# A change to a kernel

A Trainium2 kernel in Tile for eight cores. Each change is traced through the code before it is run; then its result is given, and at the end why.

## The inputs

From the reference program:

~~~python
kernel_name = 'mk_adaln_d1_jaxref_r4_58890e'
_drawn_inputs = setup_float32
def setup_float32(seed: int=0):
    np.random.seed(seed)
    _w = jnp.asarray
    def _L0_attn_setup():
        import jax, jax.numpy as jnp
        import numpy as np
        B, T, EMB, HEADS = (4, 512, 256, 16)
        CHUNK = EMB // HEADS
        key = jax.random.key(0)
        kx, kq, kk, kv, ku = jax.random.split(key, 5)
        s = CHUNK ** (-0.5)
        return {'x': jax.random.normal(kx, (B, T, EMB), jnp.float32), 'Wq': jax.random.normal(kq, (CHUNK, CHUNK), jnp.float32) * s, 'Wk': jax.random.normal(kk, (CHUNK, CHUNK), jnp.float32) * s, 'Wv': jax.random.normal(kv, (CHUNK, CHUNK), jnp.float32) * s, 'Wu': jax.random.normal(ku, (EMB, EMB), jnp.float32) * EMB ** (-0.5), 'bu': jnp.zeros((EMB,), jnp.float32)}
    _L0_attn_in = _L0_attn_setup()
    def _L0_ffn_setup():
        import jax, jax.numpy as jnp
        import numpy as np
        E = 16
        K = 4
        NG = 4
        TG = 2
        SCALE = 2.5
        NORM_TOPK = True
        H = 256
        I = 128
        SH_I = I * 2
        B, S = (2, 512)
        key = jax.random.key(0)
        ks = jax.random.split(key, 9)
        def w(k, shape, fan_in):
            return jax.random.normal(k, shape, jnp.float32) * (1.0 / np.sqrt(fan_in))
        return {'hidden_states': jax.random.normal(ks[0], (B, S, H), jnp.float32), 'gate_w': w(ks[1], (E, H), H), 'gate_bias': jnp.zeros((E,), jnp.float32), 'Wg': w(ks[2], (E, I, H), H), 'Wu': w(ks[3], (E, I, H), H), 'Wd': w(ks[4], (E, H, I), I), 'Ws_g': w(ks[5], (SH_I, H), H), 'Ws_u': w(ks[6], (SH_I, H), H), 'Ws_d': w(ks[7], (H, SH_I), SH_I)}
    _L0_ffn_in = _L0_ffn_setup()
    _L0_c = _w((lambda *s: np.random.randn(*s).astype(np.float32) * 0.05)(1, 256))
    _L0_wmod = _w((lambda *s: np.random.randn(*s).astype(np.float32) * 0.05)(256, 6 * 256) * 256 ** (-0.5))
    _d = {'L0_attn_x': _L0_attn_in['x'], 'L0_attn_Wq': _L0_attn_in['Wq'], 'L0_attn_Wk': _L0_attn_in['Wk'], 'L0_attn_Wv': _L0_attn_in['Wv'], 'L0_attn_Wu': _L0_attn_in['Wu'], 'L0_attn_bu': _L0_attn_in['bu'], 'L0_ffn_gate_w': _L0_ffn_in['gate_w'], 'L0_ffn_gate_bias': _L0_ffn_in['gate_bias'], 'L0_ffn_Wg': _L0_ffn_in['Wg'], 'L0_ffn_Wu': _L0_ffn_in['Wu'], 'L0_ffn_Wd': _L0_ffn_in['Wd'], 'L0_ffn_Ws_g': _L0_ffn_in['Ws_g'], 'L0_ffn_Ws_u': _L0_ffn_in['Ws_u'], 'L0_ffn_Ws_d': _L0_ffn_in['Ws_d'], 'L0_c': _L0_c, 'L0_wmod': _L0_wmod}
    _x0 = _d['L0_attn_x']
    _d['L0_attn_x'] = jax.random.normal(jax.random.fold_in(jax.random.key(0), 1), (1, 4096, 256), dtype=_x0.dtype)
    del _x0
    return _d
def setup_float32(seed=0):
    import zlib
    import numpy as np
    out = dict(_drawn_inputs(seed))
    spreads = {'L0_attn_bu': (0.0, 0.1), 'L0_ffn_gate_bias': (0.0, 0.1)}
    factors = {}
    for name, (base, spread) in spreads.items():
        noise = np.random.default_rng([zlib.crc32(name.encode()), seed]).standard_normal(out[name].shape)
        drawn = base * np.exp(spread * noise) if base else spread * noise
        out[name] = jnp.asarray(drawn.astype(out[name].dtype))
    for name, factor in factors.items():
        out[name] = (out[name] * factor).astype(out[name].dtype)
    return out
def setup_inputs():
    return {k: jnp.asarray(v).astype(jnp.bfloat16) for k, v in setup_float32(0).items()}
~~~

## The kernel

This version passes the check below. Parts that the changes do not touch are left out, as marked.

~~~python
import numpy as np
import ml_dtypes
from concourse import mybir, bass
from concourse.libnrt import (
    PhysicalAddress,
    get_dma_mask_from_physical,
    logical_to_physical_core_id,
)
ACT = mybir.ActivationFunctionType
ALU = mybir.AluOpType
AX = mybir.AxisListType
F32 = mybir.dt.float32
BF = mybir.dt.bfloat16
I32 = mybir.dt.int32
PE = mybir.EngineType.PE
POOL = mybir.EngineType.Pool
T, D, H, C = 4096, 256, 16, 16
NB = 32
NQ = 512
# ... lines 20 to 23 left out
def _consts():
    ident = np.eye(128, dtype=np.float32)
    bm = np.zeros((128, 8, 32), np.float32)
    for p in range(128):
        bm[p, p // 16, :16] = 1.0
    rep = np.zeros((128, 128), np.float32)
# ... lines 30 to 32 left out
    sel = np.zeros((128, 16, 128), np.float32)
# ... lines 34 to 43 left out
        m[r] = (p <= 8 * q + r).astype(np.float32)
    return m.astype(ml_dtypes.bfloat16)
def kernel(tc, ins, outs):
    nc = tc.nc
    V, S, G, P, SP = nc.vector, nc.scalar, nc.gpsimd, nc.tensor, nc.sync
    x = ins["L0_attn_x"]
    out = outs[0]
    cb_d = nc.inline_tensor(_consts(), name="cbf")
# ... lines 52 to 66 stand in the diff
        tc.psum_pool(name="psb", bufs=1) as psb,
        tc.psum_pool(name="psv", bufs=1) as psv,
    ):
        ALL = {PE, POOL, mybir.EngineType.Activation, mybir.EngineType.DVE, mybir.EngineType.SP}
        def tile_a():
            return psa.tile([128, 4, 512], F32, name="scA")
        def tile_b():
            return psb.tile([128, 3, 512], F32, name="scB")
        def tile_v():
            return psv.tile([128, 512], F32, name="pv")
        pieces = [[0, 15, 16, 17], [12, 13, 14], [18, 19, 20], [9, 10, 11], [21, 22, 23], [6, 7, 8], [24, 25, 26],
                  [3, 4, 5], [27, 28, 29], [1, 2], [30, 31]]
        batches = [[0], [1, 2], [3, 4], [5, 6], [7, 8], [9, 10]]
        where = {}
        for pi, pc in enumerate(pieces):
# ... lines 82 to 108 stand in the diff
                if pi == 0:
                    t = cst.tile([128, 4, D], BF, name="xp0")
                    SP.dma_start(out=t[:, 0, :], in_=x[0, 0:128, :])
                    SP.dma_start(out=t[:, 1:4, :], in_=x[0, 15 * 128 : 18 * 128, :].rearrange("(b p) d -> p b d", p=128))
                else:
                    t = xpool.tile([128, 3, D], BF, name="xp")
                    SP.dma_start(
                        out=t[:, 0 : len(pc), :],
                        in_=x[0, pc[0] * 128 : (pc[-1] + 1) * 128, :].rearrange("(b p) d -> p b d", p=128),
# ... lines 118 to 127 stand in the diff
                if pi < 5:
                    if pi == 0:
                        ka = cst.tile([128, 8192], BF, name="KA")
                        ko = 0
                    KT[pi] = ka[:, ko : ko + 512 * len(pc)].rearrange("p (b g t) -> p b g t", g=4, t=128)
                    ko += 512 * len(pc)
                else:
                    KT[pi] = cst.tile([128, len(pc), 4, 128], BF, name=f"K{pi}")[:]
# ... lines 136 to 140 left out
            one11 = cst.tile([1, 128], BF, name="one11")
# ... lines 142 to 144 left out
            S.activation(out=warm[:], in_=warm[:], func=ACT.Exp)
            wkr = cst.tile([16, 2, 8, 32], BF, name="wkr")
            G.memset(wkr[:], 0.0)
            ql = cst.tile([128, 2, 8, 32], BF, name="ql")
            G.memset(ql[:], 0.0)
            wqr = cst.tile([16, 8, 16], BF, name="wqr")
            G.tensor_copy(out=wqr[:], in_=bc(wqkv[:, 0, :].unsqueeze(1), [16, 8, 16]))
            G.tensor_scalar(out=wkr[:, 0, :, 0:16], in0=bc(wqkv[:, 1, :].unsqueeze(1), [16, 8, 16]), scalar1=1.0 / 16, scalar2=None, op0=ALU.mult)
# ... lines 153 to 182 stand in the diff
            for k in range(2):
                P.matmul(pv0[:, k * 128 : (k + 1) * 128], lhsT=scb[:, k * 128 : (k + 1) * 128], rhs=one11[:], start=True, stop=True, skip_group_check=True)
            P.matmul(pv0[:, 256:512], lhsT=wqr[:].rearrange("p h c -> p (h c)"), rhs=wkr[:, 0].rearrange("p h c -> p (h c)"), start=True, stop=True, skip_group_check=True)
            cT = cst.tile([128, 2, 128], BF, name="cT")
            S.copy(out=cT[:], in_=pv0[:, 0:256].rearrange("p (k m) -> p k m", k=2))
            for j in range(4):
                for k in range(2):
# ... lines 190 to 297 stand in the diff
                for n, sn, dst in (("Wg", "Ws_g", wgT), ("Wu", "Ws_u", wuT)):
                    SP.dma_start_transpose(
                        out=dst[:, :, 0:16, :].rearrange("p k e i -> p k (e i)"),
                        in_=ins["L0_ffn_" + n].rearrange("e i h -> (e i) h"))
                    SP.dma_start_transpose(
                        out=dst[:, :, 16:18, :].rearrange("p k e i -> p k (e i)"), in_=ins["L0_ffn_" + sn][:, :])
                SP.dma_start_transpose(
                    out=wdT[:, 0:16, :].rearrange("p e d -> p (e d)").unsqueeze(1), in_=ins["L0_ffn_Wd"].rearrange("e h i -> (e h) i"))
                SP.dma_start_transpose(out=wdT[:, 16:18, :], in_=ins["L0_ffn_Ws_d"][:, :])
# ... lines 307 to 317 stand in the diff
                V.tensor_scalar(out=ab[:], in0=src, scalar1=-1.0, scalar2=None, op0=ALU.mult)
                V.tensor_tensor(out=ab[:], in0=src, in1=ab[:], op=ALU.max)
# ... lines 320 to 359 stand in the diff
                    V.tensor_copy(out=vl[:, k, 16:17], in_=uc[:, k : k + 1])
                V.memset(oh[:], 0.0)
                V.memset(oh[:, 16:17], 1.0)
            def fold_wuv(gs):
                pm = tile_b()
                for i, g in enumerate(gs):
                    P.matmul(pm[:, i, 0:256], lhsT=vl[:, g // 2, (g % 2) * 128 : (g % 2) * 128 + 128], rhs=wu_T[:, g // 2, :], start=True, stop=(g != 0))
                    if g == 0:
                        P.matmul(pm[:, i, 0:256], lhsT=oh[:], rhs=bu[:], start=False, stop=True)
                for i, g in enumerate(gs):
                    V.tensor_tensor(out=wuv[:, g, :], in0=pm[:, i, 0:256], in1=gaB[:], op=ALU.mult)
            def gb_diag():
# ... lines 372 to 374 left out
            def fold_wd(j):
                V.tensor_tensor(
                    out=wdT[:, 2 * j : 2 * j + 2, :], in0=wdT[:, 2 * j : 2 * j + 2, :],
                    in1=bc(gbB[:].unsqueeze(1), [128, 2, D]), op=ALU.mult)
# ... lines 379 to 388 left out
            chunks = [(g, kind, ch) for g in range(4) for kind, ch in gch]
            nch = len(gch)
# ... lines 391 to 429 left out
            def emit_pv(ci, pt, acc):
                g, kind, ch = chunks[ci]
                last = ci % nch == nch - 1
                for u in range(2):
                    for j, (s, hh) in enumerate(ch):
# ... lines 435 to 438 left out
                        nb_ = NQ - 16 * b
                        pi, jj = where[b]
                        P.matmul(
                            acc[32 * hh : 32 * hh + 32, 16 * b : NQ],
                            lhsT=VP[pi][:, jj, 4 * g + hh, :],
                            rhs=pt[:, j, off : off + nb_],
                            start=(b == 0), stop=last, tile_position=(0, 32 * hh), skip_group_check=True,
# ... lines 446 to 476 stand in the diff
                    scs[ci + 2] = emit_qk(ci + 2)
                emit_pv(ci, pt, acc)
                if ci % nch == nch - 1:
                    finish_group(acc)
            S.activation(out=warm[:], in_=warm[:], func=ACT.Silu)
            x1 = cst.tile([128, 4, D], F32, name="x1")
# ... lines 483 to 506 stand in the diff
            lg = tr_tile(F32)
            for t in range(4):
                for k in range(2):
                    P.matmul(lg[:, t * 16 : t * 16 + 16], lhsT=hT[:, k, t * 128 : (t + 1) * 128], rhs=gwT[:, k, :], start=(k == 0), stop=(k == 1), skip_group_check=True)
            sg = wk.tile([128, 4, 16], F32, name="sg")
            S.activation(out=sg[:], in_=lg[:, 0:64].rearrange("p (t e) -> p t e", t=4), func=ACT.Tanh, scale=0.5)
            V.tensor_scalar(out=sg[:], in0=sg[:], scalar1=0.5, scalar2=0.5, op0=ALU.mult, op1=ALU.add)
            sf = wk.tile([128, 4, 16], F32, name="sf")
# ... lines 515 to 556 left out
            V.tensor_reduce(out=sm[:], in_=cwt[:], axis=AX.X, op=ALU.add)
            V.tensor_scalar(out=sm[:], in0=sm[:], scalar1=1e-20, scalar2=None, op0=ALU.add)
            V.reciprocal(out=sm[:], in_=sm[:])
            cwb = wk.tile([128, 4, 16], BF, name="cwb")
            V.scalar_tensor_tensor(out=cwb[:], in0=cwt[:], scalar=2.5, in1=bc(sm[:], [128, 4, 16]), op0=ALU.mult, op1=ALU.mult)
            cwT_ps = tr_tile()
            for t in range(4):
# ... lines 564 to 619 stand in the diff
~~~

## The check

Each version is built for the chip and then run in the instruction-level simulator with its race detector on. The run must end, and the outputs must be finite and agree with the reference within bounds. A version can fail by a data race, a semaphore race, a deadlock, NaN or inf, wrong values, a read of memory that it has not written, or a refusal by the build. The simulator fills memory that was never written with NaN and refuses most reads of bytes that still belong to an earlier tile. Tile gives a tile its slot at its first write; tiles of one tag take their slots in the order in which the code first writes them, while other ready work may be reordered; a deadlock over slots is found when the kernel is built.

## Change 1, to the kernel above

~~~diff
--- before.py
+++ after.py
@@ -52,15 +52,14 @@
     mk_d = nc.inline_tensor(_masks(), name="cmask")
     def bc(ap, shape):
         return ap.to_broadcast(shape)
-    pid = SP.partition_id()
     with (
         tc.sbuf_pool(name="cst", bufs=1) as cst,
         tc.sbuf_pool(name="wk", bufs=2) as wk,
-        tc.sbuf_pool(name="wst", bufs=7) as wst,
+        tc.sbuf_pool(name="wst", bufs=24) as wst,
         tc.sbuf_pool(name="ppa", bufs=3) as ppa,
         tc.sbuf_pool(name="ppb", bufs=2) as ppb,
         tc.sbuf_pool(name="w1", bufs=1) as w1,
-        tc.sbuf_pool(name="xpool", bufs=5) as xpool,
+        tc.sbuf_pool(name="xpool", bufs=10) as xpool,
         tc.sbuf_pool(name="qpool", bufs=8) as qpool,
         tc.sbuf_pool(name="hpool", bufs=1) as hpool,
         tc.psum_pool(name="psa", bufs=1) as psa,
@@ -82,27 +81,6 @@
             for j, b in enumerate(pc):
                 where[b] = (pi, j)
         with tc.manual_schedule(engines=ALL):
-            crow = cst.tile([1, 256], BF, name="crow")
-            S.dma_start(out=crow[:], in_=ins["L0_c"][:, :])
-            xq = cst.tile([128, 4, D], BF, name="xq")
-            SP.dma_start(
-                out=xq[:],
-                in_=x.rearrange("o (t p r) d -> (o r) p t d", r=8, p=128)[bass.ds(pid, 1)].rearrange(
-                    "o p t d -> (o p) t d"
-                ),
-            )
-            wmod = cst.tile([128, 2, 1536], BF, name="wmod")
-            wm = ins["L0_wmod"].rearrange("(k p) n -> p k n", p=128)
-            S.dma_start(out=wmod[:, :, 0:512], in_=wm[:, :, 0:512])
-            wqkv = cst.tile([16, 3, 16], BF, name="wqkv")
-            for i, n in enumerate(["L0_attn_Wq", "L0_attn_Wk", "L0_attn_Wv"]):
-                G.dma_start(out=wqkv[:, i, :], in_=ins[n][:, :])
-            cw = cst.tile([128, 512 + 2048], BF, name="cw")
-            S.dma_start(out=cw[:, 0:512], in_=cb_d[:, 0:512])
-            ident = cw[:, 0:128]
-            bm = cw[:, 128:384]
-            rep = cw[:, 384:512]
-            sel = cw[:, 512:2560].rearrange("p (e m) -> p e m", e=16)
             xp = {}
             def load_piece(pi):
                 pc = pieces[pi]
@@ -118,10 +96,35 @@
                     )
                 xp[pi] = t
             load_piece(0)
+            crow = cst.tile([1, 256], BF, name="crow")
+            S.dma_start(out=crow[:], in_=ins["L0_c"][:, :])
+            wmod = cst.tile([128, 2, 1536], BF, name="wmod")
+            wm = ins["L0_wmod"].rearrange("(k p) n -> p k n", p=128)
+            S.dma_start(out=wmod[:, :, 0:512], in_=wm[:, :, 0:512])
+            wqkv = cst.tile([16, 3, 16], BF, name="wqkv")
+            for i, n in enumerate(["L0_attn_Wq", "L0_attn_Wk", "L0_attn_Wv"]):
+                G.dma_start(out=wqkv[:, i, :], in_=ins[n][:, :])
+            cw = cst.tile([128, 512 + 2048], BF, name="cw")
+            S.dma_start(out=cw[:, 0:512], in_=cb_d[:, 0:512])
+            ident = cw[:, 0:128]
+            bm = cw[:, 128:384]
+            rep = cw[:, 384:512]
+            sel = cw[:, 512:2560].rearrange("p (e m) -> p e m", e=16)
+            pid = SP.partition_id()
+            xq = cst.tile([128, 4, D], BF, name="xq")
+            SP.dma_start(
+                out=xq[:],
+                in_=x.rearrange("o (t p r) d -> (o r) p t d", r=8, p=128)[bass.ds(pid, 1)].rearrange(
+                    "o p t d -> (o p) t d"
+                ),
+            )
             load_piece(1)
             load_piece(2)
+            SP.dma_start(out=wmod[:, :, 512:1536], in_=wm[:, :, 512:1536])
             mask = cst.tile([128, 16], BF, name="mask")
             SP.dma_start(out=mask[:], in_=mk_d[bass.ds(pid, 1)].rearrange("o p m -> (o p) m"))
+            for pi in range(3, 11):
+                load_piece(pi)
             VP, KT = {}, {}
             for pi, pc in enumerate(pieces):
                 VP[pi] = cst.tile([128, len(pc), 16, 32], BF, name=f"V{pi}")
@@ -153,30 +156,55 @@
             G.tensor_copy(out=wkr[:, 1, :, 0:16], in_=bc(wqkv[:, 2, :].unsqueeze(1), [16, 8, 16]))
             for pi in (1, 2):
                 fill_v(G, pi)
-            def rstd_of(st, n, eng):
-                s, d, v, y, t, r, nb = (wst.tile([128, 8], F32, name="ln")[:, 0:n] for _ in range(7))
-                eng.tensor_tensor(out=d, in0=st[:, :, 1], in1=st[:, :, 4], op=ALU.subtract)
-                eng.tensor_tensor(out=v, in0=st[:, :, 2], in1=st[:, :, 5], op=ALU.add)
-                eng.tensor_tensor(out=s, in0=st[:, :, 1], in1=st[:, :, 4], op=ALU.add)
-                eng.tensor_scalar(out=v, in0=v, scalar1=1.0 / 256, scalar2=1e-5, op0=ALU.mult, op1=ALU.add)
-                eng.scalar_tensor_tensor(out=d, in0=d, scalar=0.25, in1=d, op0=ALU.mult, op1=ALU.mult)
-                eng.tensor_tensor(out=v, in0=v, in1=d, op=ALU.add)
-                eng.tensor_scalar(
-                    out=y.bitcast(I32), in0=v.bitcast(I32), scalar1=-0.5, scalar2=1597463007.0, op0=ALU.mult, op1=ALU.add
-                )
-                for it in range(2):
-                    dst = r if it == 1 else y
-                    eng.scalar_tensor_tensor(out=t, in0=y, scalar=-0.5, in1=y, op0=ALU.mult, op1=ALU.mult)
-                    eng.tensor_tensor(out=t, in0=t, in1=v, op=ALU.mult)
-                    eng.scalar_tensor_tensor(out=dst, in0=t, scalar=1.5, in1=y, op0=ALU.add, op1=ALU.mult)
-                eng.scalar_tensor_tensor(out=nb, in0=s, scalar=-0.5, in1=r, op0=ALU.mult, op1=ALU.mult)
-                return r, nb
+            gbias = cst.tile([1, 16], BF, name="gbias")
+            G.dma_start(out=gbias[:], in_=ins["L0_ffn_gate_bias"][None, :])
+            def ln_chain(st, n, want_nb=False):
+                def nt():
+                    return wst.tile([128, 8], F32, name="ln")[:, 0:n]
+                R = {}
+                d, v, sm_, w, y, yk, t = (nt() for _ in range(7))
+                R["mean"], R["r"] = nt(), nt()
+                fs = [
+                    lambda: V.tensor_tensor(out=d, in0=st[:, :, 1], in1=st[:, :, 4], op=ALU.subtract),
+                    lambda: V.tensor_tensor(out=v, in0=st[:, :, 2], in1=st[:, :, 5], op=ALU.add),
+                    lambda: V.scalar_tensor_tensor(out=d, in0=d, scalar=64.0, in1=d, op0=ALU.mult, op1=ALU.mult),
+                    lambda: V.tensor_tensor(out=sm_, in0=st[:, :, 1], in1=st[:, :, 4], op=ALU.add),
+                    lambda: V.scalar_tensor_tensor(out=w, in0=d, scalar=256 * 1e-5, in1=v, op0=ALU.add, op1=ALU.add),
+                    lambda: V.tensor_scalar(out=R["mean"], in0=sm_, scalar1=0.5, scalar2=None, op0=ALU.mult),
+                    lambda: V.tensor_scalar(
+                        out=y.bitcast(I32), in0=w.bitcast(I32), scalar1=-0.5, scalar2=1597463007.0, op0=ALU.mult, op1=ALU.add),
+                    lambda: V.tensor_tensor(out=t, in0=y, in1=y, op=ALU.mult),
+                    lambda: V.tensor_scalar(out=yk, in0=y, scalar1=-5.0, scalar2=None, op0=ALU.mult),
+                    lambda: V.tensor_tensor(out=w, in0=t, in1=w, op=ALU.mult),
+                    lambda: V.scalar_tensor_tensor(out=t, in0=w, scalar=-4.2, in1=w, op0=ALU.add, op1=ALU.mult),
+                    lambda: V.scalar_tensor_tensor(out=t, in0=t, scalar=7.0, in1=w, op0=ALU.add, op1=ALU.mult),
+                    lambda: V.scalar_tensor_tensor(out=R["r"], in0=t, scalar=-7.0, in1=yk, op0=ALU.add, op1=ALU.mult),
+                ]
+                if want_nb:
+                    R["nb"] = nt()
+                    fs.append(lambda: V.scalar_tensor_tensor(
+                        out=R["nb"], in0=sm_, scalar=-0.5, in1=R["r"], op0=ALU.mult, op1=ALU.mult))
+                return fs, R
+            def weave(main, fill, at):
+                for i, f in enumerate(main):
+                    f()
+                    if i in at and fill:
+                        fill.pop(0)()
+                while fill:
+                    fill.pop(0)()
             th = w1.tile([1, 256], F32, name="th")
             S.activation(out=th[:], in_=crow[:], func=ACT.Tanh, scale=0.5)
             sc_c = w1.tile([1, 256], F32, name="sc_c")
             scb = w1.tile([1, 256], BF, name="scb")
+            st = wk.tile([128, 8, 6], F32, name="st_k")
+            V.bn_stats(out=st[:, 4, :], in_=xp[0][:, 0, :])
             V.scalar_tensor_tensor(out=sc_c[:], in0=th[:], scalar=1.0, in1=crow[:], op0=ALU.add, op1=ALU.mult)
+            V.bn_stats(out=st[:, 5, :], in_=xp[0][:, 1, :])
             V.tensor_scalar(out=scb[:], in0=sc_c[:], scalar1=0.5, scalar2=None, op0=ALU.mult)
+            for j in range(2, 4):
+                V.bn_stats(out=st[:, 4 + j, :], in_=xp[0][:, j, :])
+            for t in range(4):
+                V.bn_stats(out=st[:, t, :], in_=xq[:, t, :])
             pa = tile_a()
             pb = tile_b()
             pv0 = tile_v()
@@ -190,108 +218,125 @@
                     P.matmul(pb[:, 0, j : j + 1], lhsT=wmod[:, k, 128 * j : 128 * j + 128], rhs=cT[:, k, 0:1], start=(k == 0), stop=(k == 1))
             for k in range(2):
                 P.matmul(pb[:, 1, 0:512], lhsT=cT[:, k, :], rhs=wmod[:, k, 0:512], start=(k == 0), stop=(k == 1))
-            st = wk.tile([128, 8, 6], F32, name="st_k")
-            for t in range(4):
-                V.bn_stats(out=st[:, t, :], in_=xq[:, t, :])
             bmA = cst.tile([128, 8, 16], BF, name="bmA")
-            V.tensor_tensor(
-                out=bmA[:], in0=pv0[:, 256:512].rearrange("p (h c) -> p h c", h=8)[:, :, 0:16],
-                in1=bm.rearrange("p (h c) -> p h c", h=8)[:, :, 0:16], op=ALU.mult)
-            for j in range(4):
-                V.bn_stats(out=st[:, 4 + j, :], in_=xp[0][:, j, :])
-            rq, nq_ = rstd_of(st, 8, V)
             mcol = cst.tile([128, 8], F32, name="mcol")
-            V.tensor_copy(out=mcol[:, 0:2], in_=pb[:, 0, 0:2])
-            V.tensor_scalar(out=mcol[:, 2:4], in0=pb[:, 0, 2:4], scalar1=1.0, scalar2=None, op0=ALU.add)
+            ch_, R0 = ln_chain(st, 8, want_nb=True)
+            weave(ch_, [
+                lambda: V.tensor_tensor(
+                    out=bmA[:], in0=pv0[:, 256:512].rearrange("p (h c) -> p h c", h=8)[:, :, 0:16],
+                    in1=bm.rearrange("p (h c) -> p h c", h=8)[:, :, 0:16], op=ALU.mult),
+                lambda: V.tensor_copy(out=mcol[:, 0:2], in_=pb[:, 0, 0:2]),
+                lambda: V.tensor_scalar(out=mcol[:, 2:4], in0=pb[:, 0, 2:4], scalar1=1.0, scalar2=None, op0=ALU.add),
+            ], (6, 9, 10))
+            rq, mq, nq_ = R0["r"], R0["mean"], R0["nb"]
             zq = w1.tile([128, 4, D], BF, name="zq")
-            def v_write(eng, pi, j, r, nb):
+            def v_write(eng, pi, j, r, mean, nb=None):
                 o = VP[pi][:, j, :, 0:16]
                 i_ = xp[pi][:, j, :].rearrange("p (h c) -> p h c", h=16)
                 if eng is S:
                     S.activation(out=o, in_=i_, func=ACT.Identity, scale=r, bias=nb)
                 else:
-                    eng.tensor_scalar(out=o, in0=i_, scalar1=r, scalar2=nb, op0=ALU.mult, op1=ALU.add)
+                    eng.tensor_scalar(out=o, in0=i_, scalar1=mean, scalar2=r, op0=ALU.subtract, op1=ALU.mult)
             def k_dma(pi):
-                n = len(pieces[pi])
                 SP.dma_start_transpose(
                     out=KT[pi].rearrange("p b g t -> p (b g) t"), in_=VP[pi][:].rearrange("p b h c -> p (b h c)"))
-            for t in range(4):
-                V.tensor_scalar(out=zq[:, t, :], in0=xq[:, t, :], scalar1=rq[:, t : t + 1], scalar2=nq_[:, t : t + 1], op0=ALU.mult, op1=ALU.add)
-                v_write(S, 0, t, rq[:, 4 + t : 5 + t], nq_[:, 4 + t : 5 + t])
+            for t, eng in ((0, S), (1, G), (2, S), (3, G)):
+                v_write(eng, 0, t, rq[:, 4 + t : 5 + t], mq[:, 4 + t : 5 + t], nq_[:, 4 + t : 5 + t])
             k_dma(0)
+            zt = pa[:, 0:2, :].rearrange("p a b -> p (a b)").bitcast(BF)
+            zqT = hpool.tile([128, 2, NQ], BF, name="hT")
+            def zq_half(k):
+                for t in range(4):
+                    c = slice(k * 128, (k + 1) * 128)
+                    V.tensor_scalar(out=zq[:, t, c], in0=xq[:, t, c], scalar1=mq[:, t : t + 1], scalar2=rq[:, t : t + 1], op0=ALU.subtract, op1=ALU.mult)
+                    P.transpose(zt[:, k * 1024 + t * 128 : k * 1024 + (t + 1) * 128], zq[:, t, c], ident)
+            zq_half(0)
             V.scalar_tensor_tensor(
                 out=ql[:, :, :, 0:16],
                 in0=pb[:, 1, 256:512].rearrange("p (k h c) -> p k h c", k=2, h=8), scalar=1.0,
                 in1=bc(bmA[:].unsqueeze(1), [128, 2, 8, 16]), op0=ALU.add, op1=ALU.mult)
-            zt = pa[:, 0:2, :].rearrange("p a b -> p (a b)").bitcast(BF)
-            zqT = hpool.tile([128, 2, NQ], BF, name="hT")
+            V.tensor_scalar(out=zqT[:, 0, :], in0=zt[:, 0:512], scalar1=mcol[:, 2:3], scalar2=mcol[:, 0:1], op0=ALU.mult, op1=ALU.add)
+            Q = [qpool.tile([128, NQ], BF, name="Q") for _ in range(4)]
+            def q_mm(g, dst):
+                P.matmul(dst, lhsT=ql[:, g // 2].rearrange("p h c -> p (h c)")[:, (g % 2) * 128 : (g % 2) * 128 + 128], rhs=zqT[:, g // 2, :], start=True, stop=True)
+            q_mm(0, pa[:, 2, :])
+            V.tensor_copy(out=Q[0][:], in_=pa[:, 2, :])
+            zq_half(1)
+            S.activation(out=zqT[:, 1, :], in_=zt[:, 1024:1536], func=ACT.Identity, scale=mcol[:, 3:4], bias=mcol[:, 1:2])
+            modr = cst.tile([128, 1536], F32, name="modr")
+            rvr = cst.tile([128, 256], F32, name="rvr")
+            gbiasB = cst.tile([128, 16], F32, name="gbiasB")
+            S.copy(out=modr[:, 0:512], in_=pb[:, 1, :])
             for k in range(2):
-                for t in range(4):
-                    P.transpose(zt[:, k * 1024 + t * 128 : k * 1024 + (t + 1) * 128], zq[:, t, k * 128 : (k + 1) * 128], ident)
-            V.tensor_scalar(out=zqT[:, 0, :], in0=zt[:, 0:512], scalar1=mcol[:, 2:3], scalar2=mcol[:, 0:1], op0=ALU.mult, op1=ALU.add)
-            S.activation(out=zqT[:, 1, :], in_=zt[:, 1024:1536], func=ACT.Identity, scale=mcol[:, 3:4], bias=mcol[:, 1:2])
-            Q = []
-            for g in range(4):
-                dst = (pa[:, 2, :], pa[:, 3, :], pb[:, 2, :], pv0[:])[g]
-                P.matmul(dst, lhsT=ql[:, g // 2].rearrange("p h c -> p (h c)")[:, (g % 2) * 128 : (g % 2) * 128 + 128], rhs=zqT[:, g // 2, :], start=True, stop=True)
-                qt = qpool.tile([128, NQ], BF, name="Q")
-                if g % 2 == 0:
-                    V.tensor_copy(out=qt[:], in_=dst)
-                else:
-                    S.copy(out=qt[:], in_=dst)
-                Q.append(qt)
-            def prep_batch(bi):
-                fs = []
-                st_ = {}
-                def stats():
-                    st_["s"] = wk.tile([128, 8, 6], F32, name="st_k")
-                col = 0
-                cols = []
-                for pi in batches[bi]:
-                    for j in range(len(pieces[pi])):
-                        cols.append((pi, j, col))
-                        col += 1
-                n = col
-                for i, (pi, j, c) in enumerate(cols):
-                    def f(i=i, pi=pi, j=j, c=c):
-                        if i == 0:
-                            stats()
-                        V.bn_stats(out=st_["s"][:, c, :], in_=xp[pi][:, j, :])
-                    fs.append(f)
-                def newton():
-                    st_["r"] = rstd_of(st_["s"][:, 0:n, :], n, V)
-                fs.append(newton)
-                for pi, j, c in cols:
-                    def f(pi=pi, j=j, c=c):
-                        r, nb = st_["r"]
-                        v_write(V, pi, j, r[:, c : c + 1], nb[:, c : c + 1])
-                        if j == len(pieces[pi]) - 1:
+                P.matmul(pb[:, 2, :], lhsT=cT[:, k, :], rhs=wmod[:, k, 512:1024], start=(k == 0), stop=(k == 1))
+            for j in range(4):
+                for k in range(2):
+                    c0 = 768 + 128 * j
+                    P.matmul(pv0[:, j : j + 1], lhsT=wmod[:, k, c0 : c0 + 128], rhs=cT[:, k, 0:1], start=(k == 0), stop=(k == 1), skip_group_check=True)
+            P.matmul(pv0[:, 16:32], lhsT=one11[:], rhs=gbias[:], start=True, stop=True, skip_group_check=True)
+            P.matmul(pv0[:, 256:512], lhsT=rep[0:16, :], rhs=wkr[:, 1].rearrange("p h c -> p (h c)"), start=True, stop=True, skip_group_check=True)
+            S.copy(out=modr[:, 512:1024], in_=pb[:, 2, :])
+            S.copy(out=mcol[:, 4:8], in_=pv0[:, 0:4])
+            S.copy(out=gbiasB[:], in_=pv0[:, 16:32])
+            S.copy(out=rvr[:], in_=pv0[:, 256:512])
+            ready = {0}
+            def prep_lists(bi):
+                cols = [(pi, j) for pi in batches[bi] for j in range(len(pieces[pi]))]
+                n = len(cols)
+                stt = wk.tile([128, 8, 6], F32, name="st_k")
+                stats = [
+                    (lambda c=c, pi=pi, j=j: V.bn_stats(out=stt[:, c, :], in_=xp[pi][:, j, :])) for c, (pi, j) in enumerate(cols)
+                ]
+                chain, R = ln_chain(stt[:, 0:n, :], n)
+                writes = []
+                for c, (pi, j) in enumerate(cols):
+                    def f(c=c, pi=pi, j=j):
+                        last = j == len(pieces[pi]) - 1
+                        v_write(G if j == 1 else V, pi, j, R["r"][:, c : c + 1], R["mean"][:, c : c + 1])
+                        if last:
                             k_dma(pi)
                             ready.add(pi)
-                            if pi + 4 < len(pieces) :
-                                load_piece(pi + 4)
-                    fs.append(f)
-                return fs
-            ready = {0}
-            load_piece(3)
-            load_piece(4)
-            for f in prep_batch(1):
-                f()
+                    writes.append(f)
+                return stats, chain, writes
+            def prep_all():
+                stats, chain, writes = prep_lists(1)
+                for f in stats:
+                    f()
+                    yield
+                for bi in range(1, 6):
+                    nxt = prep_lists(bi + 1) if bi < 5 else ([], [], [])
+                    fill = list(nxt[0])
+                    for i, f in enumerate(chain):
+                        f()
+                        if i in (5, 6, 8, 9, 10, 11) and fill:
+                            fill.pop(0)()
+                            yield
+                    while fill:
+                        fill.pop(0)()
+                        yield
+                    for f in writes:
+                        f()
+                        yield
+                    stats, chain, writes = nxt
+            prep = prep_all()
+            for _ in range(6):
+                next(prep)
             for pi in range(3, 11):
                 fill_v(G, pi)
-            pend_prep = [f for bi in range(2, 6) for f in prep_batch(bi)]
             wu_T = cst.tile([128, 2, D], BF, name="wu_T")
             bu = cst.tile([1, D], BF, name="bu")
-            gbias = cst.tile([1, 16], BF, name="gbias")
             wgT = cst.tile([128, 2, 18, I], BF, name="wgT")
             wuT = cst.tile([128, 2, 18, I], BF, name="wuT")
             wdT = cst.tile([128, 18, D], BF, name="wdT")
             gwT = cst.tile([128, 2, 16], BF, name="gwT")
             def late_loads():
-                G.dma_start(out=wmod[:, :, 512:1536], in_=wm[:, :, 512:1536])
                 G.dma_start(out=bu[:], in_=ins["L0_attn_bu"][None, :])
                 G.dma_start(out=cw[:, 512:2560], in_=cb_d[:, 512:2560])
-                G.dma_start(out=gbias[:], in_=ins["L0_ffn_gate_bias"][None, :])
+            def last_mod():
+                pm = tile_b()
+                for k in range(2):
+                    P.matmul(pm[:, 0, 0:256], lhsT=cT[:, k, :], rhs=wmod[:, k, 1280:1536], start=(k == 0), stop=(k == 1))
+                V.tensor_copy(out=modr[:, 1280:1536], in_=pm[:, 0, 0:256])
             def weight_transposes():
                 SP.dma_start_transpose(out=wu_T[:], in_=ins["L0_attn_Wu"][:, :])
                 SP.dma_start_transpose(out=gwT[:], in_=ins["L0_ffn_gate_w"][:, :])
@@ -307,11 +352,9 @@
             gaB = cst.tile([128, D], F32, name="gaB")
             gbB = cst.tile([128, D], F32, name="gbB")
             gbI = cst.tile([128, 2, D], BF, name="gbI")
-            gbiasB = cst.tile([128, 16], F32, name="gbiasB")
             wuv = cst.tile([128, 4, D], BF, name="wuv")
             vl = w1.tile([128, 2, 256], BF, name="vl")
             oh = w1.tile([1, 128], BF, name="oh")
-            sab = cst.tile([128, 512], F32, name="sab")
             def clampg(dst, src):
                 ab = w1.tile([128, D], F32, name="cg")
                 sg_ = w1.tile([128, D], F32, name="cs")
@@ -320,40 +363,22 @@
                 V.tensor_scalar(out=sg_[:], in0=src, scalar1=0.0, scalar2=2.0, op0=ALU.is_ge, op1=ALU.mult)
                 V.tensor_scalar(out=sg_[:], in0=sg_[:], scalar1=-1.0, scalar2=None, op0=ALU.add)
                 V.scalar_tensor_tensor(out=dst[:], in0=ab[:], scalar=0.25, in1=sg_[:], op0=ALU.max, op1=ALU.mult)
-            def mod_rest():
-                pm = tile_b()
-                for i, n in ((0, 0), (1, 512), (2, 1024)):
-                    for k in range(2):
-                        P.matmul(pm[:, i, :], lhsT=cT[:, k, :], rhs=wmod[:, k, n : n + 512], start=(k == 0), stop=(k == 1))
-                V.tensor_copy(out=sab[:, 0:256], in_=pm[:, 0, 0:256])
-                V.tensor_scalar(out=sab[:, 256:512], in0=pm[:, 0, 256:512], scalar1=1.0, scalar2=None, op0=ALU.add)
-                clampg(gaB, pm[:, 1, 0:256])
-                clampg(gbB, pm[:, 2, 256:512])
             def mod_cols():
-                pm = tile_b()
-                for j in range(4):
-                    for k in range(2):
-                        c0 = 768 + 128 * j
-                        P.matmul(pm[:, 0, j : j + 1], lhsT=wmod[:, k, c0 : c0 + 128], rhs=cT[:, k, 0:1], start=(k == 0), stop=(k == 1))
-                P.matmul(pm[:, 1, 0:16], lhsT=one11[:], rhs=gbias[:], start=True, stop=True)
-                P.matmul(pm[:, 2, 0:256], lhsT=rep[0:16, :], rhs=wkr[:, 1].rearrange("p h c -> p (h c)"), start=True, stop=True)
-                V.tensor_copy(out=mcol[:, 4:6], in_=pm[:, 0, 0:2])
-                V.tensor_scalar(out=mcol[:, 6:8], in0=pm[:, 0, 2:4], scalar1=1.0, scalar2=None, op0=ALU.add)
-                V.tensor_copy(out=gbiasB[:], in_=pm[:, 1, 0:16])
+                V.tensor_scalar(out=mcol[:, 6:8], in0=mcol[:, 6:8], scalar1=1.0, scalar2=None, op0=ALU.add)
                 ut = w1.tile([128, 2, 8, 16], F32, name="ut")
                 uc = w1.tile([128, 2], F32, name="uc")
                 rvm = w1.tile([128, 8, 16], F32, name="rvm")
                 V.tensor_tensor(
-                    out=rvm[:], in0=pm[:, 2, 0:256].rearrange("p (h c) -> p h c", h=8)[:, :, 0:16],
+                    out=rvm[:], in0=rvr[:].rearrange("p (h c) -> p h c", h=8)[:, :, 0:16],
                     in1=bm.rearrange("p (h c) -> p h c", h=8)[:, :, 0:16], op=ALU.mult)
                 V.memset(vl[:], 0.0)
-                V.tensor_tensor(
+                V.scalar_tensor_tensor(
                     out=vl[:].rearrange("p k (h c) -> p k h c", h=8)[:, :, :, 0:16],
-                    in0=sab[:, 256:512].rearrange("p (k h c) -> p k h c", k=2, h=8),
-                    in1=bc(rvm[:].unsqueeze(1), [128, 2, 8, 16]), op=ALU.mult)
+                    in0=modr[:, 256:512].rearrange("p (k h c) -> p k h c", k=2, h=8), scalar=1.0,
+                    in1=bc(rvm[:].unsqueeze(1), [128, 2, 8, 16]), op0=ALU.add, op1=ALU.mult)
                 V.tensor_tensor(
                     out=ut[:],
-                    in0=sab[:, 0:256].rearrange("p (k h c) -> p k h c", k=2, h=8),
+                    in0=modr[:, 0:256].rearrange("p (k h c) -> p k h c", k=2, h=8),
                     in1=bc(rvm[:].unsqueeze(1), [128, 2, 8, 16]), op=ALU.mult)
                 V.tensor_reduce(out=uc[:], in_=ut[:].rearrange("p k h c -> p k (h c)"), axis=AX.X, op=ALU.add)
                 for k in range(2):
@@ -446,31 +471,42 @@
                         )
             On = []
             def finish_group(acc):
-                osb = wk.tile([128, NQ], F32, name="osb")
-                V.tensor_copy(out=osb[:], in_=acc[:])
-                rl = wk.tile([128, NQ], F32, name="rl")
-                V.stream_shuffle(rl[:], osb[:], [16] * 32)
-                V.reciprocal(out=rl[:], in_=rl[:])
+                ot = wk.tile([128, 16, 32], F32, name="ot")
+                V.transpose(ot[:].rearrange("p a b -> p (a b)"), acc[:])
+                rl = wk.tile([128, 16, 1], F32, name="rl")
+                V.reciprocal(out=rl[:], in_=ot[:, :, 16:17])
+                om = wk.tile([128, 16, 32], BF, name="om")
+                V.tensor_tensor(out=om[:], in0=ot[:], in1=bc(rl[:], [128, 16, 32]), op=ALU.mult)
                 on = qpool.tile([128, NQ], BF, name="Q")
-                V.tensor_tensor(out=on[:], in0=osb[:], in1=rl[:], op=ALU.mult)
+                V.transpose(on[:], om[:].rearrange("p a b -> p (a b)"))
                 On.append(on)
             NCH = len(chunks)
-            side = {nch + 2: [late_loads, weight_transposes], nch + 5: [mod_rest], nch + 9: [mod_cols], nch + 13: [lambda: fold_wuv([0, 1])],
-                    nch + 17: [lambda: fold_wuv([2, 3])], 2 * nch + 1: [gb_diag]}
+            side = {4: [late_loads], nch + 1: [lambda: clampg(gaB, modr[:, 512:768])], nch + 3: [mod_cols],
+                    nch + 6: [lambda: fold_wuv([0, 1])], nch + 10: [lambda: fold_wuv([2, 3])], nch + 13: [last_mod],
+                    nch + 15: [lambda: clampg(gbB, modr[:, 1280:1536])], 2 * nch + 1: [gb_diag]}
             for j in range(9):
                 side[2 * nch + 4 + 2 * j] = [lambda j=j: fold_wd(j)]
             scs = {0: emit_qk(0), 1: emit_qk(1)}
             acc = None
+            prepping = True
             for ci in range(NCH):
                 if ci % nch == 0:
                     acc = tile_v()
                 pt = emit_exp(ci, scs.pop(ci))
-                if pend_prep:
-                    for _ in range(min(4, len(pend_prep))):
-                        pend_prep.pop(0)()
-                    need = {where[b][0] for c in chunks[ci : ci + 5] for s, _ in c[2] for b in s}
-                    while not need <= ready:
-                        pend_prep.pop(0)()
+                if ci == 1:
+                    qp = tile_b()
+                    for g in range(1, 4):
+                        q_mm(g, qp[:, g - 1, :])
+                        S.copy(out=Q[g][:], in_=qp[:, g - 1, :])
+                n_ = 0
+                while prepping:
+                    need = {where[b][0] for c in chunks[ci : ci + 5] for s_, _ in c[2] for b in s_}
+                    if n_ >= 4 and need <= ready:
+                        break
+                    n_ += 1
+                    if next(prep, "end") == "end":
+                        prepping = False
+                        weight_transposes()
                 for f in side.get(ci, []):
                     f()
                 if ci + 2 < NCH:
@@ -483,24 +519,30 @@
             st2 = wk.tile([128, 8, 6], F32, name="st_k")
             ap_ = tile_a()
             for t in range(4):
-                a_ = ap_[:, t, 0:256]
-                for g in range(4):
-                    P.matmul(a_, lhsT=On[g][:, t * 128 : (t + 1) * 128], rhs=wuv[:, g, :], start=(g == 0), stop=(g == 3), skip_group_check=True)
-            for t in range(4):
-                a_ = ap_[:, t, 0:256]
-                V.tensor_tensor(out=x1[:, t, :], in0=a_, in1=xq[:, t, :], op=ALU.add)
-                V.bn_stats(out=st2[:, t, :], in_=x1[:, t, :])
-            r2, n2 = rstd_of(st2[:, 0:4, :], 4, V)
+                P.matmul(ap_[:, t, 0:256], lhsT=ident, rhs=xq[:, t, :], start=True, stop=False)
+                for g in range(3):
+                    P.matmul(ap_[:, t, 0:256], lhsT=On[g][:, t * 128 : (t + 1) * 128], rhs=wuv[:, g, :], start=False, stop=False)
+            for t in range(4):
+                P.matmul(ap_[:, t, 0:256], lhsT=On[3][:, t * 128 : (t + 1) * 128], rhs=wuv[:, 3, :], start=False, stop=True)
+                V.bn_stats(out=st2[:, t, :], in_=ap_[:, t, 0:256])
+            fs, R2 = ln_chain(st2[:, 0:4, :], 4, want_nb=True)
+            for f in fs:
+                f()
             z2 = w1.tile([128, 4, D], BF, name="zq")
             hT = hpool.tile([128, 2, NQ], BF, name="hT")
             zp = tile_b()
             zt2 = zp[:, 0:2, :].rearrange("p a b -> p (a b)").bitcast(BF)
             for t in range(4):
-                V.tensor_scalar(out=z2[:, t, :], in0=x1[:, t, :], scalar1=r2[:, t : t + 1], scalar2=n2[:, t : t + 1], op0=ALU.mult, op1=ALU.add)
-                for k in range(2):
+                if t % 2 == 0:
+                    V.tensor_scalar(out=z2[:, t, :], in0=ap_[:, t, 0:256], scalar1=R2["mean"][:, t : t + 1], scalar2=R2["r"][:, t : t + 1], op0=ALU.subtract, op1=ALU.mult)
+                else:
+                    S.activation(out=z2[:, t, :], in_=ap_[:, t, 0:256], func=ACT.Identity, scale=R2["r"][:, t : t + 1], bias=R2["nb"][:, t : t + 1])
+            for k in range(2):
+                for t in (0, 1, 2, 3):
                     P.transpose(zt2[:, k * 1024 + t * 128 : k * 1024 + (t + 1) * 128], z2[:, t, k * 128 : (k + 1) * 128], ident)
-            for k in range(2):
-                V.tensor_scalar(out=hT[:, k, :], in0=zt2[:, k * 1024 : k * 1024 + 512], scalar1=mcol[:, 6 + k : 7 + k], scalar2=mcol[:, 4 + k : 5 + k], op0=ALU.mult, op1=ALU.add)
+            V.tensor_scalar(out=hT[:, 0, :], in0=zt2[:, 0:512], scalar1=mcol[:, 6:7], scalar2=mcol[:, 4:5], op0=ALU.mult, op1=ALU.add)
+            S.activation(out=hT[:, 1, :], in_=zt2[:, 1024:1536], func=ACT.Identity, scale=mcol[:, 7:8], bias=mcol[:, 5:6])
+            S.copy(out=x1[:], in_=ap_[:, :, 0:256])
             def tr_tile(dt=BF):
                 t = tile_v()
                 return t[:].bitcast(BF) if dt == BF else t
@@ -564,56 +606,90 @@
                 P.transpose(cwT_ps[0:16, t * 128 : (t + 1) * 128], cwb[:, t, :], ident)
             cwT = w1.tile([16, NQ], BF, name="cwT")
             V.tensor_copy(out=cwT[:], in_=cwT_ps[0:16, 0:512])
-            acts = []
+            EA = tile_a()
+            EB = tile_b()
+            yp01 = EB[:, 2, :]
+            def slot(i):
+                return (EA[:, 0:2, :], EA[:, 2:4, :], EB[:, 0:2, :])[i % 3]
+            fin = [cst.tile([128, D], BF, name=f"fin{t}") for t in range(4)]
+            def down_h(yp, t, first):
+                for k in range(2):
+                    P.matmul(yp, lhsT=hT[:, k, t * 128 : (t + 1) * 128], rhs=gbI[:, k, :], start=(first and k == 0), stop=False, skip_group_check=True)
+            def down(yp, t, e, a, last):
+                P.matmul(yp, lhsT=a[:, t * 128 : (t + 1) * 128], rhs=wdT[:, e, :], start=False, stop=last, skip_group_check=True)
+            def final(yp, t):
+                V.tensor_tensor(out=fin[t][:], in0=yp, in1=x1[:, t, :], op=ALU.add)
             order = [16, 17] + list(range(16))
-            for n_, e in enumerate(order):
-                hp = tile_a() if n_ % 2 == 0 else tile_b()
+            steps = [16, 17]
+            for e in range(0, 16, 2):
+                steps += [(e, e + 1), e, e + 1]
+            down_h(yp01[:, 0:256], 0, True)
+            down_h(yp01[:, 256:512], 1, False)
+            acts, cwf = [], {}
+            pend = []
+            for n_, e in enumerate(steps):
+                hp = slot(n_)
+                if isinstance(e, tuple):
+                    for j in range(2):
+                        P.matmul(hp[:, j, :], lhsT=sel[0:16, e[j], :], rhs=cwT[:], start=True, stop=True)
+                    cf = wk.tile([128, 2, NQ], BF, name="cwf")
+                    S.copy(out=cf[:], in_=hp)
+                    cwf[e[0]], cwf[e[1]] = cf[:, 0, :], cf[:, 1, :]
+                    continue
                 for j, w in enumerate((wgT, wuT)):
                     for k in range(2):
                         P.matmul(hp[:, j, :], lhsT=w[:, k, e, :], rhs=hT[:, k, :], start=(k == 0), stop=(k == 1))
-                if e < 16:
-                    P.matmul(hp[:, 2, :], lhsT=sel[0:16, e, :], rhs=cwT[:], start=True, stop=True)
                 sl = wk.tile([128, NQ], BF, name="sl")
                 S.activation(out=sl[:], in_=hp[:, 0, :], func=ACT.Silu)
-                if n_ % 3 == 0:
-                    at = cst.tile([128, 3, 16, 32], BF, name=f"V{1 + n_ // 3}")
-                a = at[:, n_ % 3].rearrange("p h c -> p (h c)")
+                i = len(acts)
+                if i % 3 == 0:
+                    at = cst.tile([128, 3, 16, 32], BF, name=f"V{1 + i // 3}")
+                a = at[:, i % 3].rearrange("p h c -> p (h c)")
                 if e < 16:
                     tt = wk.tile([128, NQ], BF, name="tt")
                     V.tensor_tensor(out=tt[:], in0=hp[:, 1, :], in1=sl[:], op=ALU.mult)
-                    V.tensor_tensor(out=a, in0=hp[:, 2, :], in1=tt[:], op=ALU.mult)
+                    V.tensor_tensor(out=a, in0=tt[:], in1=cwf[e], op=ALU.mult)
                 else:
                     V.tensor_tensor(out=a, in0=hp[:, 1, :], in1=sl[:], op=ALU.mult)
                 acts.append((e, a))
-            fin = cst.tile([128, 4, D], BF, name="fin")
-            for t in range(4):
-                yp = tile_v()[:, 0:D]
-                for k in range(2):
-                    P.matmul(yp, lhsT=hT[:, k, t * 128 : (t + 1) * 128], rhs=gbI[:, k, :], start=(k == 0), stop=False)
+                pend.append((e, a))
+                if len(pend) > 2:
+                    for t in range(2):
+                        down(yp01[:, 256 * t : 256 * t + 256], t, *pend[0], False)
+                    pend.pop(0)
+            for i, (e, a) in enumerate(pend):
+                for t in range(2):
+                    down(yp01[:, 256 * t : 256 * t + 256], t, e, a, i == len(pend) - 1)
+            for t in range(2):
+                final(yp01[:, 256 * t : 256 * t + 256], t)
+            for t in range(2, 4):
+                yp = EA[:, t, 0:256]
+                down_h(yp, t, True)
                 for i, (e, a) in enumerate(acts):
-                    P.matmul(yp, lhsT=a[:, t * 128 : (t + 1) * 128], rhs=wdT[:, e, :], start=False, stop=(i == len(acts) - 1))
-                V.tensor_tensor(out=fin[:, t, :], in0=yp, in1=x1[:, t, :], op=ALU.add)
-        recv = cst.tile([128, 8192], BF, name="KA")[:].rearrange("p (t r d) -> p t r d", t=4, r=8)
-        G.memset(recv, 0.0)
-        with tc.collective(replica_groups=[list(range(8))], shared_outs=[recv], sems=1) as cc:
+                    down(yp, t, e, a, i == 17)
+                final(yp, t)
+        rv_ = cst.tile([128, 8192], BF, name="KA")[:].rearrange("p (t r d) -> p t r d", t=4, r=8)
+        recv = [rv_[:, t] for t in range(4)]
+        with tc.collective(replica_groups=[list(range(8))], shared_outs=recv, sems=4) as cc:
             for arm in tc.SwitchCoreId([POOL]):
                 rank = arm.logical % 8
                 base = arm.logical - rank
                 dst = logical_to_physical_core_id(base, arm.node_id_4)
                 if rank == 0:
-                    cc.wait_entry_barrier(synchronizes=[recv])
+                    cc.wait_entry_barrier(synchronizes=recv)
                     total = 0
                     for r in range(1, 8):
                         src = logical_to_physical_core_id(base + r, arm.node_id_4)
-                        total += 4 * get_dma_mask_from_physical(src, dst).bit_count()
-                    G.tensor_copy(out=recv[:, :, 0, :], in_=fin[:])
-                    cc.wait_inc(cc.sems[0], total, acquire=[recv])
+                        total += get_dma_mask_from_physical(src, dst).bit_count()
+                    for t in range(4):
+                        G.tensor_copy(out=recv[t][:, 0, :], in_=fin[t][:])
+                        cc.wait_inc(cc.sems[t], total, acquire=[recv[t]])
                 else:
                     pa_ = PhysicalAddress.from_phys(dst, node_id=arm.node_id_4)
                     for t in range(4):
                         cc.remote_dma(
-                            recv[:, t, rank, :], fin[:, t, :], remote_sem=cc.sems[0], pid=pa_.pnc, routing_id=pa_.rid,
+                            recv[t][:, rank, :], fin[t][:], remote_sem=cc.sems[t], pid=pa_.pnc, routing_id=pa_.rid,
                             dma_engine_mask=get_dma_mask_from_physical(arm.pa.phys, dst))
         for t in range(4):
             SP.dma_start(
-                out=out[0, t * 1024 : (t + 1) * 1024, :].rearrange("(p r) d -> p r d", r=8), in_=recv[:, t, :, :])
+                out=out[0, t * 1024 : (t + 1) * 1024, :].rearrange("(p r) d -> p r d", r=8), in_=recv[t])
~~~

### Trace

**Step 1. The hunks in order.**
- Pools: `wst` goes from 7 to 24 slots, `xpool` from 5 to 10. `pid` moves.
- Loads: piece 0 comes first, `wmod[:, :, 512:1536]` moves to SP, and pieces 3 to 10 are loaded up front.
- `rstd_of` becomes `ln_chain`/`weave`. The first `bn_stats` move.
- Prologue: Q[0] only, `zq` in halves, `modr`, `rvr`, `gbiasB` and `mcol[:, 4:8]` from `pb` and `pv0`. Preparation becomes a generator.
- `mod_rest` is removed, `last_mod` added, and `mod_cols` reads SBUF.
- `finish_group` uses 32×32 transposes, and the `side` table changes.
- The residual goes through PE into `ap_`. `z2` and `hT` are split between V and S.
- The expert loop runs over `EA`, `EB`, `yp01` and `cwf`. `fin` becomes four tiles.
- Tail: `G.memset(recv, 0.0)` is removed. There are four `recv` views and four semaphores.

**Step 2. Is the new rsqrt right?** `w` = 64·d² + 2.56e-3 + M2 sums = 256(var+eps), so y ≈ 1/(16σ). With u = y²w, the result is -5y(u³ - 4.2u² + 7u - 7). At u=1 this is 16y. The first three derivatives are -8, 12 and -30, which equal those of 16·u^(-1/2). `nb` = -0.5·(sum of means)·r. The values hold.

**Step 3. Slots of "ln" and "st_k".** One chain takes 9 tiles, or 10 with `nb`, against 24 slots. `stt` of batch bi+1 is first written at chain index 5 or later, while batch bi's `stt` is last read at index 3. Two slots therefore suffice. `xpool` has ten tiles for pieces 1 to 10, so no load waits on a release. Growth is 5·1536 B there; no total can be formed from the printed lines.

**Step 4. Prologue banks.** `pv0[:, j : j + 1]` runs k=0 with start and then k=1. Each start clears bits over the bank, but a pair finishes before the next starts, and older columns keep their data. Readers of the earlier `pv0` contents (`cT`, `bmA`) precede in program order, and Tile tracks banks. `modr[:, 1024:1280]` is never written; no printed line reads it. `gaB` reads 512:768, from `pb[:, 2]`. `gbB` reads 1280:1536, from `last_mod`. `mcol[:, 6:8]` receives its +1 in `mod_cols`, before `hT`.

**Step 5. Can the preparation fall behind?** `ready` starts as {0}. At ci=0 the loop advances until every piece for chunks 0 to 4 is in `ready`, before `emit_qk(2)`. `emit_qk(0)` and `emit_qk(1)` rely on piece 0 alone; `gch` is left out. Blocks 0, 15, 16 and 17 pair by length into three 512-column slots times four heads, 12 against the 7 these chunks hold, which is consistent. `weight_transposes` runs when the generator ends, within group 0, before `fold_wuv` at nch+6.

**Step 6. Do the even positions stall for ever?** At nch+6, `fold_wuv` takes `tile_b` while a pending chunk may still hold `scB`. The PE write then waits for the exp of chunk ci+1. That exp is next on ACT, and its scores were issued on PE at ci-1. It needs nothing behind the waiting PE instruction in the printed lines, so this delays without closing a cycle. At ci=1, `qp` follows the exp of chunk 1. Q[1..3] are needed only from group 1.

**Step 7. `finish_group`.** `V.transpose` puts channel c of block a at `ot[:, a, c]` within its quadrant, so the row sum is `ot[:, :, 16:17]`. The second transpose restores the layout in bf16. The inputs are one PSUM or one SBUF tensor, which is legal on VectorE.

**Step 8. Residual and experts.** Each `ap_[:, t, 0:256]` is one group in its own bank: ident starts, On[3] stops. `yp01` holds two groups in one bank. Only `down_h(..., 0, True)` starts; the second group finds its bits cleared and overwrites. The Trainium skill's PSUM page gives exactly this idiom for disjoint columns. Step i uses slot i%3, and the last (25) lands in `EA[:, 2:4, :]`, read by V before `EA[:, 2, 0:256]` restarts. `acts` takes V1 to V6, each three blocks long. `cwf` pairs rotate through two slots. All traced reads follow their writes.

**Step 9. The tail: who writes `recv` on each core?** Before, `G.memset(recv, 0.0)` wrote all 8192 columns on every core. Now the first tile named "KA" held K^T of pieces 0 to 4 (4+3+3+3+3 = 16 blocks, 16·512 = 8192 columns), and `rv_` is a second tile in that one slot.

Rank 0: `G.tensor_copy(out=recv[t][:, 0, :], ...)` writes index 0. Seven remote DMAs write indices 1 to 7, and `wait_inc(cc.sems[t], total, acquire=[recv[t]])` waits for one transfer per sender on its own semaphore. The old factor 4 goes with one semaphore per t, so the counts agree.

Rank 3, a middle one: its arm holds only `cc.remote_dma(recv[t][:, rank, :], fin[t][:], ...)`, whose destination is core 0. Nothing writes rank 3's own `recv`. The same holds for ranks 1 and 7.

**Step 10. Is that `recv` read on those cores?** The final `SP.dma_start(out=out[...], in_=recv[t])` stands after the `SwitchCoreId` block, with no rank condition, so it executes on all eight cores. On ranks 1 to 7 it reads 4·2048 columns of a tile with no local write and no incoming write. The bytes beneath are the K^T of the first "KA". The simulator refuses most reads of bytes that still belong to an earlier tile. Whether `shared_outs` counts as taking over the bytes is not visible; as printed, it moves no data on those cores.

**Step 11. Entry order.** The removed memset also made Pool wait for the PE reads of the first "KA". On rank 0, whether `wait_entry_barrier(synchronizes=recv)` or the opening of the collective with `shared_outs=recv` now carries that order is not printed. No race can be shown from it.

**Step 12. Weighing.** The arithmetic, PSUM groups, slots and semaphore counts traced hold. The fault that stands is the unwritten `recv` on seven cores, read on every schedule by the final DMA. It should appear as a read of another tile's bytes. A pass remains possible if declaring `recv` shared satisfies the simulator, because the stale bytes are finite and core 0's output is complete. The forecast is a refused read.

Verdict before the run: it reads memory that it has not written, or goes out of bounds (chance of passing: 36 in 100).

### Result

The version read memory that it had not written, or went out of bounds.

~~~text
concourse.bass_interp.WorkerFailure: Worker process crashed during simulation: 2 (exit code 1), 4 (exit code 1), 5 (exit code 1), 7 (exit code 1), 8 (exit code 1)
Worker 2 raised RuntimeError: Attempt to read data for sbuf tensor KA_2531 (id: 324) accessed memory that's potentially conflicting with
- KA_173 (line 133, id: 24)
(The other workers' errors are in this exception's `raised`, and on stderr.)
~~~

## Trying a fix

Steps 9 and 10 found it. KA_2531 is `rv_`, read by the final `SP.dma_start`; KA_173, line 133, is the first "KA" tile. With the memset removed, ranks 1 to 7 never write it. A repair can initialise it there; ahead of the collective it covers every core.

~~~diff
--- before.py
+++ after.py
@@ -671,4 +671,5 @@
         rv_ = cst.tile([128, 8192], BF, name="KA")[:].rearrange("p (t r d) -> p t r d", t=4, r=8)
         recv = [rv_[:, t] for t in range(4)]
+        G.memset(rv_, 0.0)
         with tc.collective(replica_groups=[list(range(8))], shared_outs=recv, sems=4) as cc:
             for arm in tc.SwitchCoreId([POOL]):
~~~

The memset writes all 8192 columns on each core, after the last reads of K^T in that slot, so the final DMA finds bytes of its own tile. The collective names all four views in `shared_outs`, and the entry barrier that the senders wait for should keep the remote writes behind the memset, as before the change. No space or semaphore count changes. The risk is a race, or wrong values on rank 0, that the crash hid; the rest of the trace makes that unlikely. Chance of passing: 88 in 100.

The patched version passed the check.

The pass confirms that a local write of the second "KA" before the collective removes the refused read; the patched version was not run on a chip. The patch cures the fault, but gives up one part of the change: the whole clear is back in the tail, on rank 0 too, where the gather fills every slice. A memset only in the arms of ranks 1 to 7 is another place, untested.

## Why change 1 failed

The rule that decides comes from the check's description: most reads of bytes that still belong to an earlier tile are refused, this DMA's among them. Before the change, `G.memset(recv, 0.0)` gave those bytes to the new tile on every core, whatever its rank.

On a chip those cores would store stale K^T instead of zeros. By the code, the gathered result is whole only on rank 0, so the read itself harms nothing there. Whether the other cores' outputs matter is not printed.

The trace in hindsight. The forecast was right, and steps 9 and 10 hold.

Step 10's doubt, whether `shared_outs` "counts as taking over the bytes", is settled: it does not. Step 11 stopped at the unprinted insides of `wait_entry_barrier` and of the opening. The first run stopped on the read, and the patched version has the memset again, so neither run settles whether the barrier alone would carry that order.

Step 5 rested partly on `gch`, which is left out. Its counts fit what is printed: piece 0's four blocks in three slots for each of four heads give 12, against the 4 + 3 = 7 banks of one `scA` and one `scB`; that chunks 0 and 1 are filled so is not printed. Two wordings are off, and the forecast rests on neither. Step 9 lets `wait_inc` wait: by default it executes nothing and only declares the count, and it is this core's later reads and writes of `recv[t]` that wait for it. Step 8 has V read all of the last expert's slot: S reads `EA[:, 2, :]` for the Silu, and V reads only `EA[:, 3, :]`.

To carry over. When a change removes the memset of a receive buffer, check on each rank that local or arriving writes cover every byte that is read there afterwards. A byte that they leave out still belongs to the earlier tile of the slot, or was never written.
